# A change to a kernel

A Trainium2 kernel in raw Bass for eight cores. Each change is traced through the code before it is run; then its result is given, and at the end why.

## The inputs

From the reference program:

~~~python
kernel_name = 'mk_seq_postln_d2_jaxref_r8_5086c0'
~~~

The reference program's inputs, by name, type and shape, before any split over the cores:

~~~text
L0_attn_x: float32 [16, 256, 128]
L0_attn_log_A: float32 [128, 32]
L0_attn_B_w: float32 [32, 128]
L0_attn_B_b: float32 [32]
L0_attn_C_w: float32 [32, 128]
L0_attn_C_b: float32 [32]
L0_attn_D_skip: float32 [128]
L0_attn_dt_w: float32 [128, 128]
L0_attn_dt_b: float32 [128]
L0_ffn_w_freq_real: float32 [128, 128]
L0_ffn_w_freq_imag: float32 [128, 128]
L0_ffn_bias: float32 [128]
L1_attn_xk: float32 [4, 128, 128]
L1_attn_xv: float32 [4, 128, 128]
L1_attn_time_decay: float32 [128, 1]
L1_attn_time_first: float32 [128, 1]
L1_attn_time_mix_k: float32 [1, 1, 128]
L1_attn_time_mix_v: float32 [1, 1, 128]
L1_attn_time_mix_r: float32 [1, 1, 128]
L1_attn_Wk: float32 [128, 128]
L1_attn_Wv: float32 [128, 128]
L1_attn_Wr: float32 [128, 128]
L1_attn_Wo: float32 [128, 128]
L1_ffn_w_gate: float32 [352, 128]
L1_ffn_w_up: float32 [352, 128]
L1_ffn_w_down: float32 [128, 352]
~~~

## The kernel

This version passes the check below. Parts that the changes do not touch are left out, as marked.

~~~python
from contextlib import ExitStack
import numpy as np
import concourse.bass as bass
from concourse import mybir
F32 = mybir.dt.float32
BF16 = mybir.dt.bfloat16
ALU = mybir.AluOpType
ACT = mybir.ActivationFunctionType
AX = mybir.AxisListType
CORES = 8
P = 128
BATCH, SEQ = 16, 256
NSEQ = BATCH // CORES
T = NSEQ * SEQ
NT = T // P
TPS = SEQ // P
NST = 32
DL = P // NST
NG = P // DL
QD = P // 32
FF = 352
FCH = [(0, 128), (128, 128), (256, 96)]
NFT = len(FCH)
QB = 16
WGU = 2 * NFT * P
WQN = WGU + FF
LN_EPS = 1e-5
LN_SCALE = P ** -0.5
LN_SHIFT = (LN_EPS / P) ** 0.5
K_CLAMP, K_EPS = 60.0, 1e-8
X_STEPS = 7
SQ_SCALE = (2.0 ** 22 / 6.0) ** 0.5
SQ_BASE = 171.0 * 2.0 ** 15
TIE_DOWN = 1.0 + 2.0 ** -22
VEC_QUOTIENTS = (3,)
W_HALF, W_QUARTER = WQN // 2, WQN // 4
W_GRIDS = {7: 0, 8: 1, 13: 2, 15: 3}
W_SUMS = {14: 0, 16: 1, 17: 2, 18: 3}
W_DIFFS = {19: 0, 24: 1, 26: 2, 28: 3}
(V_DTB, V_BB, V_CB, V_D, V_DECAY, V_FIRST, V_MK, V_MV, V_MR, V_BIAS, V_LOGA) = range(11)
NV = V_LOGA + NG
F_DT = NV
F_ID4 = F_DT + P
F_S0 = F_ID4 + 32
F_BC = F_S0 + QD * DL
F_X = F_BC + 2 * NST
F_RED = F_X + T
F_ID = F_RED + 60
F_END = F_ID + P
F_SECOND = F_X + SEQ
(W_FR, W_FI, W_COS, W_SIN, W_NSIN, W_K, W_V, W_R, W_O, W_CEN, W_G) = range(11)
NW = W_CEN + 1
(C_LAM0, C_FIRST, C_LAM, C_EPS, C_D1, C_1MK, C_1MV, C_1MR) = range(8)
NGL = NG // QD
NF, NM = 2, 6
NB, NH = 4, 8
ITEMS = [((g, g + 1), s) for s in range(NSEQ) for g in range(0, NG, 2)]
NI = len(ITEMS)
N0 = NI // NSEQ
BATCHES = [[i, i + 1] for i in range(0, NI - 2, 2)] + [[NI - 2], [NI - 1]]
BATCH_OF = [b for b, items in enumerate(BATCHES) for _ in items]
B0 = BATCH_OF[N0 - 1] + 1
RED_LAG = 5
VEC_READS = (NI - 1,)
READ_COUNT = [sum(j not in VEC_READS for j in range(i + 1)) for i in range(NI)]
READ_COUNT_V = [sum(j in VEC_READS for j in range(i + 1)) for i in range(NI)]
DT_BANK, U_BANK = (0, 1), (2, 3, 4)
Y_BANK = (5, 6)
NU_BANK = len(U_BANK)
Z_BANK, B_BC, C_BC = 1, 7, 4
PREP_BANK = 7
UNITS = [(0, 0, TPS)] + [(1, t, 1) for t in range(TPS)]
NU = len(UNITS)
TILES_TO = [s * TPS + t0 + n for s, t0, n in UNITS]
UNIT_OF = [u for u, (_, _, n) in enumerate(UNITS) for _ in range(n)]
A_BANK, B_BANK = (7, 0, 2), (4, 1, 3)
V_BANK = (Y_BANK[0], Y_BANK[1], Y_BANK[0])
WG_BANK, WU_BANK, WD_BANK = B_BANK[1], B_BANK[2], A_BANK[0]
G_BANK, UP_BANK = (7, 4, 0, 2), (5, 6, 1, 3)
def build(nc, first_in, mats, wq_in, out):
    with ExitStack() as ctx:
        def sb(name, shape, dt=F32):
            return ctx.enter_context(nc.sbuf_tensor(name, shape, dt))
        def sem(name):
            return ctx.enter_context(nc.semaphore(name))
        def sems(name, n=NU):
            return [sem(f"{name}{i}") for i in range(n)]
        first = sb("first", [P, F_END])
        vec, w_dt, id4, w_bc = first[:, 0:NV], first[:, F_DT:F_DT + P], first[:, F_ID4:F_S0], first[:, F_BC:F_X]
        id_first = first[:, F_S0:F_BC]
        xt, red, ident = first[:, F_X:F_RED], first[:, F_RED:F_ID], first[:, F_ID:F_END]
# ... lines 92 to 132 left out
        def both(name, shape, dt=F32):
            return [sb(f"{name}{s}", shape, dt) for s in range(NSEQ)]
# ... lines 135 to 154 left out
        x3 = both("x3", [P, SEQ])
        xn = both("xn", [P, SEQ])
        xg = both("xg", [P, SEQ], BF16)
        xq = both("xq", [P, SEQ])
        xam = both("xam", [P, SEQ // QB])
        xsc = both("xsc", [P, SEQ // QB])
        xri = both("xri", [P, SEQ // QB])
        xqT = both("xqT", [P, SEQ])
        def tiles(name, shape, dt=F32):
            return [sb(f"{name}{t}", shape, dt) for t in range(NT)]
        hg = tiles("hg", [P, FF])
        hv = tiles("hv", [P, FF])
# ... lines 167 to 171 left out
        hqT = tiles("hqT", [P, len(FCH) * P])
# ... lines 173 to 175 left out
        bank = [ctx.enter_context(nc.psum_tensor(f"bank{i}", [P, T], F32)) for i in range(8)]
# ... lines 177 to 196 left out
        k_min = sem("key_clamped"); kc_ok = sem("key_exp"); kce_ok = sem("key_first")
        kv_ok = sem("key_value"); kve_ok = sem("key_value_first"); sk_ok = sem("key_scan")
        skv_ok = sem("key_value_scan"); wk_ok = sem("denominator"); wkv_ok = sem("numerator"); wkv0_ok = sem("numerator_vector"); o10_ok = sem("gated_numerator_vector")
        rec_ok = sem("denominator_inverse"); rec_half = sem("denominator_inverse_half"); th_ok = sem("gate_tanh"); o1_ok = sem("gated_numerator")
        oT_ok = sem("time_mix"); z3_mm = sem("time_mix_rows")
        sq3 = sem("norm3_squares"); rs3 = sem("norm3_rstd"); x3_ok = sem("x3_rows")
        xq_v = sems("x_quant_vector"); xg_ok = sems("x_grid"); hgrid_ok = sems("h_grid", NT); xq_tr = sem("x_quant_transposed"); xqT_ok = sem("x_quant_out")
        gu_mm = sems("gate_up", NT); hg_ok = sems("silu", NT); h_v = sems("h_quant_vector", NT)
        h_q = sems("h_quotient", NT); h_s = sems("h_scaled_back", NT); h_tr = sems("h_transposed", NT); hqT_ok = sems("h_transposed_out", NT)
        z4_mm = sems("ffn_rows", NT); sq4 = sems("norm4_squares", NT); rs4_ok = sems("norm4_rstd", NT)
        yo_ok = sems("out_rows", NT)
        def blocks(a):
            return a.rearrange("p (b e) -> p b e", e=QB)
        def spread(s):
            return s.unsqueeze(2).to_broadcast([P, s.shape[1], QB])
        def seqs(a):
            return a.rearrange("p (s t) -> p s t", s=NSEQ)
        def tile(a, i):
            return a[:, i * P:(i + 1) * P]
        def cols(u):
            _, t0, n = UNITS[u]
            return slice(t0 * P, (t0 + n) * P)
        def tiles_of(u):
            _, t0, n = UNITS[u]
            return range(t0, t0 + n)
        def seq_cols(s):
            return slice(s * SEQ, (s + 1) * SEQ)
        def slots(a, i):
            return a[:, seq_cols(ITEMS[i][1])].unsqueeze(1).to_broadcast([P, 2, SEQ])
        def x_quotient(u):
            c = cols(u)
            return bank[B_BANK[u]][:, 0:c.stop - c.start]
        def h_on_grid(t):
            return bank[UP_BANK[t]][:, 0:FF]
        def h_quotient(t):
            return h_on_grid(t) if t in VEC_QUOTIENTS else hn[t][:, :]
        block = ctx.enter_context(nc.Block())
        prepared = {}
        @block.sync
        def _(sp):
            sp.dma_start(first[:, 0:F_SECOND], first_in[:, 0:F_SECOND]).then_inc(s_first, 16)
            sp.dma_start(first[:, F_SECOND:], first_in[:, F_SECOND:]).then_inc(s_second, 16)
            sp.dma_start(wq[:, :], wq_in).then_inc(s_wq, 16)
            sp.dma_start(mat[:, W_FR:NW, :], mats[:, W_FR:NW, :]).then_inc(s_late, 16)
            for s in range(NSEQ):
                for j, (dt_done, u_done, n) in enumerate(((hi_dt, hi_u, 1), (hi_dt, hi_u, 2), (lo_dt, lo_u, 2))):
                    sp.wait_ge(dt_done, 2 * s + n)
                    sp.wait_ge(u_done, 2 * s + n)
                    for q in range(QD):
                        sp.dma_start(du3[32 * j:32 * j + 32, :, q, seq_cols(s)],
                                     part[32 * q:32 * q + 32, :, j, seq_cols(s)]).then_inc(moved, 16)
            for t in range(NT):
                sp.wait_ge(yo_ok[t], 1)
                sp.dma_start(out[t * P:(t + 1) * P, :], yo[t][:, :]).then_inc(s_out, 16)
            sp.wait_ge(s_out, 16 * NT)
        @block.gpsimd
        def _(pool):
            nc.gpsimd.memset(nhalf[:, :], -0.5).then_inc(g_prep, 1)
            nc.gpsimd.memset(shift[:, :], LN_SHIFT).then_inc(shift_ok, 1)
            nc.gpsimd.memset(base[:, :], SQ_BASE).then_inc(base_ok, 1)
            nc.gpsimd.memset(zeros[:, :], 0.0).then_inc(g_prep, 1)
            for s in range(NSEQ):
# ... lines 259 to 268 left out
            def lowest(s):
                c = seq_cols(s)
                for k, (hi, lo) in enumerate(((hi_dt, lo_dt), (hi_u, lo_u))):
                    pool.wait_ge(hi, 2 * s + 2)
                    pool.wait_ge(lo, 2 * s + 1)
                    nc.gpsimd.tensor_tensor(part[:, k, 2, c], rest[:, k, c], part[:, k, 1, c], ALU.subtract).then_inc(lo, 1)
            lowest(0)
            pool.wait_ge(c_ok, 1)
            def second_rest():
                c = seq_cols(1)
                for k, (whole, hi, lo) in enumerate(((dtt, hi_dt, lo_dt), (uu, hi_u, lo_u))):
                    pool.wait_ge(hi, 3)
                    nc.gpsimd.tensor_tensor(rest[:, k, c], whole[:, c], part[:, k, 0, c], ALU.subtract).then_inc(lo, 1)
            def second_dt_u():
                c = seq_cols(1)
                pool.wait_ge(sp_pos, 2)
                pool.wait_ge(sp_abs, 6)
                nc.gpsimd.tensor_tensor(dtt[:, c], pos[:, c], neg[:, c], ALU.add).then_inc(dt_ok, 1)
                pool.wait_ge(dt_ok, 2)
                pool.wait_ge(s_second, 16)
                nc.gpsimd.tensor_tensor(uu[:, c], dtt[:, c], xt[:, c], ALU.mult).then_inc(u_ok, 1)
            def read(i):
                if i == N0:
                    pool.wait_ge(c_ok, 2)
                pool.wait_ge(state_ok, i + 1)
                if i >= NH:
                    pool.wait_ge(red_ok, BATCH_OF[i - NH] + 1)
                nc.gpsimd.tensor_tensor(seqs(pp[i % NH][:, :]), seqs(hh[i % NH][:, :]), slots(crep, i),
                                        ALU.mult).then_inc(read_g, 1)
            def rsqrt(i, u, squares, done):
                s, t0, n = UNITS[u]
                w = slice(t0, t0 + n)
                pool.wait_ge(squares, TILES_TO[u])
                nc.gpsimd.tensor_tensor(rstd[s][:, i, w], ss[s][:, i, w], nhalf[:, w], ALU.pow).then_inc(done, 1)
            def numerator(u):
                s, c = UNITS[u][0], cols(u)
                pool.wait_ge(kve_ok, u + 1)
                pool.wait_ge(skv_ok, u + 1)
                nc.gpsimd.tensor_tensor(wkv[s][:, c], kve[s][:, c], skv[s][:, c], ALU.add).then_inc(wkv_ok, 1)
            def gated(u):
                s, c = UNITS[u][0], cols(u)
                pool.wait_ge(wkv_ok, u)
                pool.wait_ge(th_ok, 2 * u + 2)
                nc.gpsimd.tensor_tensor(o1[s][:, c], th[s][:, c], wkv[s][:, c], ALU.mult).then_inc(o1_ok, 1)
            def normalise_h(t):
                pool.wait_ge(h_v[t], 4)
                nc.gpsimd.tensor_tensor(blocks(hn[t][:, :]), blocks(hv[t][:, :]), spread(hri[t][:, :]),
                                        ALU.mult).then_inc(h_q[t], 1)
            def requantise_h(t):
                pool.wait_ge(h_v[t], 6)
                nc.gpsimd.tensor_tensor(blocks(hv[t][:, :]), blocks(hn[t][:, :]), spread(hsc[t][:, :]),
                                        ALU.mult).then_inc(h_s[t], 1)
            def weights_on_grid(q):
                c = slice(q * W_QUARTER, (q + 1) * W_QUARTER)
                pool.wait_ge(w_grid, 3 + q // 2)
                nc.gpsimd.tensor_tensor(wn[:, c], wn[:, c], wgrid[:, c], ALU.add).then_inc(w_pool, 1)
            def weights_rounded(q):
                c = slice(q * W_QUARTER, (q + 1) * W_QUARTER)
                pool.wait_ge(w_pool, 2 + q)
                nc.gpsimd.tensor_tensor(wn[:, c], wgrid[:, c], wn[:, c], ALU.subtract).then_inc(w_pool, 1)
            def back_on_scales(begin, end):
                c, b = slice(begin, end), slice(begin // QB, end // QB)
                pool.wait_ge(w_pool, 9)
                nc.gpsimd.tensor_tensor(blocks(wq[:, c]), blocks(wn[:, c]), spread(wsc[:, b]), ALU.mult).then_inc(w_pool, 1)
            def rsqrt4(t):
                pool.wait_ge(sq4[t], 1)
                nc.gpsimd.tensor_tensor(rs4[t][:, :], ss4[t][:, :], nhalf[:, 0:1], ALU.pow).then_inc(rs4_ok[t], 1)
# ... lines 336 to 377 left out
        def _(act):
            def step(ins, name):
                prepared[name] = len(prepared) + 1
                ins.then_inc(a_prep, 1)
# ... lines 382 to 384 left out
            def softplus(s):
                c = seq_cols(s)
                z = bank[PREP_BANK if s else Z_BANK][:, 0:SEQ]
                act.wait_ge(z_mm, s + 1)
                nc.scalar.activation(neg[:, c], z, ACT.Abs, bias=vec[:, V_DTB:V_DTB + 1]).then_inc(sp_abs, 1)
                act.wait_ge(sp_abs, 3 * s + 1)
                nc.scalar.activation(neg[:, c], neg[:, c], ACT.Exp, scale=-1.0).then_inc(sp_abs, 1)
                act.wait_ge(sp_abs, 3 * s + 2)
                nc.scalar.activation(neg[:, c], neg[:, c], ACT.Ln, bias=1.0).then_inc(sp_abs, 1)
# ... lines 394 to 396 left out
            def decay(i):
                act.wait_ge(dt_sp, i + 1)
                if i >= NB:
                    act.wait_ge(state_ok, i - NB + 1)
                a, dt = seqs(av[i % NB][:, :]), seqs(bank[DT_BANK[i % 2]][:, :])
                for k, g in enumerate(ITEMS[i][0]):
                    ins = nc.scalar.activation(a[:, k, 1:SEQ], dt[:, k, 1:SEQ], ACT.Exp, scale=asc[:, g:g + 1])
                ins.then_inc(decay_ok, 1)
            def split_high(s):
                c = seq_cols(s)
                act.wait_ge(dt_ok, s + 1)
                nc.scalar.activation(part[:, 0, 0, c], dtt[:, c], ACT.Copy).then_inc(hi_dt, 1)
                act.wait_ge(u_ok, s + 1)
                nc.scalar.activation(part[:, 1, 0, c], uu[:, c], ACT.Copy).then_inc(hi_u, 1)
            def split_middle(s):
                c = seq_cols(s)
                act.wait_ge(lo_dt, 2 * s + 1)
                nc.scalar.activation(part[:, 0, 1, c], rest[:, 0, c], ACT.Copy).then_inc(hi_dt, 1)
                act.wait_ge(lo_u, 2 * s + 1)
                nc.scalar.activation(part[:, 1, 1, c], rest[:, 1, c], ACT.Copy).then_inc(hi_u, 1)
            def first_c():
                act.wait_ge(c_mm, 1)
                nc.scalar.activation(crep[:, seq_cols(0)], bank[C_BC][:, 0:SEQ], ACT.Identity,
                                     bias=vec[:, V_CB:V_CB + 1]).then_inc(c_ok, 1)
            def second_b_c():
                c = seq_cols(1)
                act.wait_ge(c_mm, 2)
                nc.scalar.activation(brep[:, c], bank[PREP_BANK][:, 0:SEQ], ACT.Identity,
                                     bias=vec[:, V_BB:V_BB + 1]).then_inc(b_ok, 1)
                nc.scalar.activation(crep[:, c], bank[PREP_BANK][:, SEQ:T], ACT.Identity,
                                     bias=vec[:, V_CB:V_CB + 1]).then_inc(c_ok, 1)
# ... lines 428 to 471 left out
            def weights_grid(step_no):
                h = step_no % 2
                c = slice(h * W_HALF, (h + 1) * W_HALF)
                if step_no < 2:
                    act.wait_ge(w_pool, 1)
                    nc.scalar.activation(wgrid[:, c], wn[:, c], ACT.Square, scale=SQ_SCALE).then_inc(w_grid, 1)
                else:
                    act.wait_ge(w_grid, 1 + h)
                    act.wait_ge(base_ok, 1)
                    nc.scalar.activation(wgrid[:, c], wgrid[:, c], ACT.Identity, bias=base[:, :]).then_inc(w_grid, 1)
            def gate_weights():
                act.wait_ge(p_prep, 5)
                step(nc.scalar.activation(wgT[:, :], bank[WG_BANK][:, 0:FF], ACT.Copy, scale=TIE_DOWN ** -2), 'wgT')
            def up_weights():
                act.wait_ge(p_prep, 6)
                step(nc.scalar.activation(wuT[:, :], bank[WU_BANK][:, 0:FF], ACT.Copy, scale=TIE_DOWN ** -2), 'wuT')
            def down_weights():
                act.wait_ge(p_prep, 7)
                for j, (_, n) in enumerate(FCH):
                    step(nc.scalar.activation(wdT[0:n, j, :], bank[WD_BANK][0:n, j * P:(j + 1) * P], ACT.Copy,
                                              scale=TIE_DOWN ** -2), f'wdT {j}')
            def y_out(u):
                s, c = UNITS[u][0], cols(u)
                act.wait_ge(red_ok, (B0, len(BATCHES))[s])
                nc.scalar.activation(yT[s][:, c], bank[Y_BANK[s]][:, c], ACT.Copy).then_inc(y_sb, 1)
            def squares(i, u, src, done):
                s = UNITS[u][0]
                for k, t in enumerate(tiles_of(u)):
                    nc.scalar.activation(squared[:, i, s, t, :], src(k, t), ACT.Square, scale=LN_SCALE, bias=shift[:, :],
                                         accum_out=ss[s][:, i, t:t + 1]).then_inc(done, 1)
            def squares1(u):
                act.wait_ge(l1_mm, u + 1)
                squares(0, u, lambda k, t: bank[A_BANK[u]][:, 2 * k * P:(2 * k + 1) * P], sq1)
            def squares2(u):
                act.wait_ge(zc_ok, TILES_TO[u])
                squares(1, u, lambda k, t: zc[UNITS[u][0]][:, t, :], sq2)
            def x2_rows(u):
                s = UNITS[u][0]
                act.wait_ge(rs2, u + 1)
                for t in tiles_of(u):
                    nc.scalar.activation(x2[s][:, t, :], zc[s][:, t, :], ACT.Copy, scale=rstd[s][:, 1, t:t + 1]).then_inc(x2_ok, 1)
            def x2_out(u):
                s, c = UNITS[u][0], cols(u)
                act.wait_ge(x2_tr, u + 1)
                nc.scalar.activation(x2T[s][:, c.start + 1:c.stop + 1], bank[A_BANK[u]][:, 0:c.stop - c.start],
                                     ACT.Copy).then_inc(x2T_ok, 1)
            def key(u):
                s, c = UNITS[u][0], cols(u)
                act.wait_ge(k_min, u + 1)
                nc.scalar.activation(kc[s][:, c], kc[s][:, c], ACT.Exp).then_inc(kc_ok, 1)
            def key_first(u):
                s, c = UNITS[u][0], cols(u)
                act.wait_ge(kc_ok, u + 1)
                nc.scalar.activation(kce[s][:, c], kc[s][:, c], ACT.Identity, bias=cst[:, C_EPS:C_EPS + 1],
                                     scale=cst[:, C_FIRST:C_FIRST + 1]).then_inc(kce_ok, 1)
            def gate(u):
                s, c = UNITS[u][0], cols(u)
                act.wait_ge(r_mm, u + 1)
                nc.scalar.activation(th[s][:, c], bank[B_BANK[u]][:, 0:c.stop - c.start], ACT.Tanh, scale=0.5).then_inc(th_ok, 1)
                act.wait_ge(th_ok, 2 * u + 1)
                nc.scalar.activation(th[s][:, c], th[s][:, c], ACT.Identity, bias=1.0).then_inc(th_ok, 1)
            def key_value_first(u):
                s, c = UNITS[u][0], cols(u)
                act.wait_ge(kv_ok, u + 1)
                nc.scalar.activation(kve[s][:, c], kv[s][:, c], ACT.Copy, scale=cst[:, C_FIRST:C_FIRST + 1]).then_inc(kve_ok, 1)
            def squares3(u):
                act.wait_ge(z3_mm, u + 1)
                squares(2, u, lambda k, t: tile(bank[A_BANK[u]][:, :], k), sq3)
            def x3_rows(u):
                s = UNITS[u][0]
                act.wait_ge(rs3, u + 1)
                for k, t in enumerate(tiles_of(u)):
                    nc.scalar.activation(tile(x3[s][:, :], t), tile(bank[A_BANK[u]][:, :], k), ACT.Copy,
                                         scale=rstd[s][:, 2, t:t + 1]).then_inc(x3_ok, 1)
            def x_grid(u):
                s, c = UNITS[u][0], cols(u)
                act.wait_ge(xq_v[u], 4)
                nc.scalar.activation(xg[s][:, c], x_quotient(u), ACT.Square, scale=SQ_SCALE).then_inc(xg_ok[u], 1)
            def h_grid(t):
                act.wait_ge(h_q[t], 1)
                nc.scalar.activation(hgrid[t][:, :], h_quotient(t), ACT.Square, scale=SQ_SCALE).then_inc(hgrid_ok[t], 1)
            def xq_out(u):
                s, c = UNITS[u][0], cols(u)
                act.wait_ge(xq_tr, u + 1)
                nc.scalar.activation(xqT[s][:, c], bank[B_BANK[u]][:, SEQ:SEQ + c.stop - c.start], ACT.Copy).then_inc(xqT_ok, 1)
            def silu(t):
                act.wait_ge(gu_mm[t], 1)
                nc.scalar.activation(hg[t][:, :], bank[G_BANK[t]][:, 0:FF], ACT.Silu).then_inc(hg_ok[t], 1)
            def h_out(t):
                act.wait_ge(h_tr[t], 1)
                nc.scalar.activation(hqT[t][:, 0:2 * P], bank[UP_BANK[t]][:, 0:2 * P], ACT.Copy).then_inc(hqT_ok[t], 1)
                nc.scalar.activation(hqT[t][0:96, 2 * P:3 * P], bank[UP_BANK[t]][0:96, 2 * P:3 * P], ACT.Copy).then_inc(hqT_ok[t], 1)
            def squares4(t):
                s, i = divmod(t, TPS)
                act.wait_ge(z4_mm[t], 1)
                nc.scalar.activation(squared[:, 3, s, i, :], bank[G_BANK[t]][:, 0:P], ACT.Square, scale=LN_SCALE, bias=shift[:, :],
                                     accum_out=ss4[t][:, :]).then_inc(sq4[t], 1)
            def out_rows(t):
                act.wait_ge(rs4_ok[t], 1)
                nc.scalar.activation(yo[t][:, :], bank[G_BANK[t]][:, 0:P], ACT.Copy, scale=rs4[t][:, :]).then_inc(yo_ok[t], 1)
            act.wait_ge(shift_ok, 1)
            split_high(0)
# ... lines 574 to 619 left out
            key(2)
            key_first(2)
            key_value_first(2)
            gate(2)
            x3_rows(0)
            squares3(1)
            nc.scalar.preload_act_table_set("silu_and_others")
            x3_rows(1)
            squares3(2)
            x_grid(0)
            x3_rows(2)
            xq_out(0)
            x_grid(1)
            x_grid(2)
            silu(0)
            silu(1)
            xq_out(1)
            silu(2)
            h_grid(0)
            xq_out(2)
            h_grid(1)
            silu(3)
            h_out(0)
            h_grid(2)
            h_out(1)
            h_grid(3)
# ... lines 646 to 656 left out
        def _(dve):
# ... lines 658 to 662 left out
            def positive(s):
                c = seq_cols(s)
                dve.wait_ge(sp_abs, 3 * s + 1)
                nc.vector.tensor_scalar(pos[:, c], bank[PREP_BANK if s else Z_BANK][:, 0:SEQ], vec[:, V_DTB:V_DTB + 1], 0.0,
                                        ALU.add, ALU.max).then_inc(sp_pos, 1)
            def first_b():
                c = seq_cols(0)
                dve.wait_ge(b_mm, 1)
                nc.vector.tensor_scalar(brep[:, c], bank[B_BC][:, 0:SEQ], vec[:, V_BB:V_BB + 1], None,
                                        ALU.add).then_inc(b_ok, 1)
            def first_rest(k, whole, hi, lo):
                c = seq_cols(0)
                dve.wait_ge(hi, 1)
                nc.vector.tensor_tensor(rest[:, k, c], whole[:, c], part[:, k, 0, c], ALU.subtract).then_inc(lo, 1)
            def selectors_by_part():
                dve.wait_ge(s_second, 16)
                for j in range((NM - NF) // 2):
                    nc.vector.tensor_copy(selp[:, j, :, :, :], ident.rearrange("p (q d) -> p q d", q=QD)
                                          [:, :, DL * (j + 1):DL * (j + 2)].unsqueeze(3)
                                          .to_broadcast([P, QD, DL, NST])).then_inc(selp_v, 1)
            def first_dt_u():
                c = seq_cols(0)
                dve.wait_ge(sp_pos, 1)
                dve.wait_ge(sp_abs, 3)
                nc.vector.tensor_tensor(dtt[:, c], pos[:, c], neg[:, c], ALU.add).then_inc(dt_ok, 1)
                dve.wait_ge(dt_ok, 1)
                nc.vector.tensor_tensor(uu[:, c], dtt[:, c], xt[:, c], ALU.mult).then_inc(u_ok, 1)
            def weight_scales():
                dve.wait_ge(s_wq, 16)
                nc.vector.tensor_reduce(wam[:, :], blocks(wq[:, :]), AX.X, ALU.max,
                                        apply_absolute_value=True).then_inc(w_steps, 1)
                dve.wait_ge(w_steps, 1)
                nc.vector.tensor_scalar(wsc[:, :], wam[:, :], TIE_DOWN / 6.0, TIE_DOWN * 1e-12, ALU.mult, ALU.max).then_inc(w_steps, 1)
                dve.wait_ge(w_steps, 2)
                nc.vector.reciprocal(wri[:, :], wsc[:, :]).then_inc(w_steps, 1)
# ... lines 698 to 703 left out
            def drive(i):
                if i == 0:
                    dve.wait_ge(b_ok, 1)
                if i == N0:
                    dve.wait_ge(b_ok, 2)
                dve.wait_ge(u_sp, i + 1)
                driven = seqs(bank[U_BANK[i % NU_BANK]][:, :])
                nc.vector.tensor_tensor(driven, driven, slots(brep, i), ALU.mult).then_inc(drive_ok, 1)
            def scan(i):
                dve.wait_ge(drive_ok, i + 1)
                dve.wait_ge(decay_ok, i + 1)
                if i >= NH:
                    dve.wait_ge(read_g, READ_COUNT[i - NH])
                nc.vector.tensor_tensor_scan(hh[i % NH][:, :], av[i % NB][:, :], bank[U_BANK[i % NU_BANK]][:, :], 0.0,
                                             ALU.mult, ALU.add).then_inc(state_ok, 1)
            def read(i):
                dve.wait_ge(state_ok, i + 1)
                dve.wait_ge(c_ok, 1 if i < N0 else 2)
                if i >= NH:
                    dve.wait_ge(red_ok, BATCH_OF[i - NH] + 1)
                nc.vector.tensor_tensor(seqs(pp[i % NH][:, :]), seqs(hh[i % NH][:, :]), slots(crep, i),
                                        ALU.mult).then_inc(read_v, 1)
            def fourier_rows(u):
                s = UNITS[u][0]
                dve.wait_ge(rs1, u + 1)
                for k, t in enumerate(tiles_of(u)):
                    nc.vector.scalar_tensor_tensor(zc[s][:, t, :], bank[A_BANK[u]][:, (2 * k + 1) * P:(2 * k + 2) * P],
                                                   rstd[s][:, 0, t:t + 1], cb_rep[:, :], ALU.mult, ALU.add).then_inc(zc_ok, 1)
            def clamp(u):
                s, c = UNITS[u][0], cols(u)
                dve.wait_ge(k_mm, u + 1)
                nc.vector.tensor_scalar(kc[s][:, c], bank[A_BANK[u]][:, 0:c.stop - c.start], K_CLAMP, None,
                                        ALU.min).then_inc(k_min, 1)
            def decayed_sum(u, total, values, done):
                s, c = UNITS[u][0], cols(u)
                start = 0.0
                if c.start:
                    dve.wait_ge(done, u)
                    start = total[s][:, c.start:c.start + 1]
                nc.vector.tensor_tensor_scan(total[s][:, c.start + 1:c.stop + 1], lam_row[:, c], values[s][:, c], start,
                                             ALU.mult, ALU.add).then_inc(done, 1)
            def key_scan(u):
                dve.wait_ge(kc_ok, u + 1)
                decayed_sum(u, sk, kc, sk_ok)
            def key_value(u):
                s, c = UNITS[u][0], cols(u)
                dve.wait_ge(kc_ok, u + 1)
                dve.wait_ge(v_mm, u + 1)
                nc.vector.tensor_tensor(kv[s][:, c], kc[s][:, c], bank[V_BANK[u]][:, 0:c.stop - c.start],
                                        ALU.mult).then_inc(kv_ok, 1)
            def key_value_scan(u):
                dve.wait_ge(kv_ok, u + 1)
                decayed_sum(u, skv, kv, skv_ok)
            def denominator(u):
                s, c = UNITS[u][0], cols(u)
                dve.wait_ge(kce_ok, u + 1)
                dve.wait_ge(sk_ok, u + 1)
                nc.vector.tensor_tensor(wk[s][:, c], kce[s][:, c], sk[s][:, c], ALU.add).then_inc(wk_ok, 1)
            def first_half_inverse():
                dve.wait_ge(wk_ok, 1)
                nc.vector.reciprocal(rec[0][:, 0:P], wk[0][:, 0:P]).then_inc(rec_half, 1)
            def inverse(u):
                s, c = UNITS[u][0], cols(u) if u else slice(P, SEQ)
                dve.wait_ge(wk_ok, u + 1)
                nc.vector.reciprocal(rec[s][:, c], wk[s][:, c]).then_inc(rec_ok, 1)
            def first_numerator():
                dve.wait_ge(kve_ok, 1)
                dve.wait_ge(skv_ok, 1)
                nc.vector.tensor_tensor(wkv[0][:, :], kve[0][:, :], skv[0][:, 0:SEQ], ALU.add).then_inc(wkv0_ok, 1)
            def first_gated():
                dve.wait_ge(wkv0_ok, 1)
                dve.wait_ge(th_ok, 2)
                nc.vector.tensor_tensor(o1[0][:, :], th[0][:, :], wkv[0][:, :], ALU.mult).then_inc(o10_ok, 1)
            def time_mix(u):
                s, c = UNITS[u][0], cols(u)
                dve.wait_ge(rec_ok, u + 1)
                if u == 0:
                    dve.wait_ge(rec_half, 1)
                    dve.wait_ge(o10_ok, 1)
                else:
                    dve.wait_ge(o1_ok, u)
                nc.vector.tensor_tensor(oT[s][:, c], o1[s][:, c], rec[s][:, c], ALU.mult).then_inc(oT_ok, 1)
            def quantise_x(u, begin, end):
                s, c = UNITS[u][0], cols(u)
                b = slice(c.start // QB, c.stop // QB)
                for step in range(begin, end):
                    if step == 0:
                        dve.wait_ge(x3_ok, TILES_TO[u])
                    else:
                        dve.wait_ge(xq_v[u], step)
                    if step == 0:
                        ins = nc.vector.tensor_reduce(xam[s][:, b], blocks(x3[s][:, c]), AX.X, ALU.max,
                                                      apply_absolute_value=True)
                    if step == 1:
                        ins = nc.vector.tensor_scalar(xsc[s][:, b], xam[s][:, b], TIE_DOWN / 6.0, TIE_DOWN * 1e-12, ALU.mult, ALU.max)
                    if step == 2:
                        ins = nc.vector.reciprocal(xri[s][:, b], xsc[s][:, b])
                    if step == 3:
                        ins = nc.vector.tensor_tensor(blocks(x_quotient(u)), blocks(x3[s][:, c]), spread(xri[s][:, b]), ALU.mult)
                    if step == 4:
                        dve.wait_ge(xg_ok[u], 1)
                        ins = nc.vector.scalar_tensor_tensor(x_quotient(u), xg[s][:, c], SQ_BASE, x_quotient(u), ALU.add, ALU.add)
                    if step == 5:
                        ins = nc.vector.scalar_tensor_tensor(xn[s][:, c], xg[s][:, c], SQ_BASE, x_quotient(u), ALU.add, ALU.subtract)
                    if step == 6:
                        ins = nc.vector.tensor_tensor(blocks(xq[s][:, c]), blocks(xn[s][:, c]), spread(xsc[s][:, b]), ALU.mult)
                    ins.then_inc(xq_v[u], 1)
            def hidden(t, begin, end):
                for step in range(begin, end):
                    if step == 0:
                        dve.wait_ge(hg_ok[t], 1)
                        ins = nc.vector.tensor_tensor(hv[t][:, :], hg[t][:, :], bank[UP_BANK[t]][:, 0:FF], ALU.mult)
                    else:
                        dve.wait_ge(h_v[t], step)
                    if step == 1:
                        ins = nc.vector.tensor_reduce(ham[t][:, :], blocks(hv[t][:, :]), AX.X, ALU.max,
                                                      apply_absolute_value=True)
                    if step == 2:
                        ins = nc.vector.tensor_scalar(hsc[t][:, :], ham[t][:, :], TIE_DOWN / 6.0, TIE_DOWN * 1e-12, ALU.mult, ALU.max)
                    if step == 3:
                        ins = nc.vector.reciprocal(hri[t][:, :], hsc[t][:, :])
                    ins.then_inc(h_v[t], 1)
            def quotient_h(t):
                dve.wait_ge(h_v[t], 4)
                nc.vector.tensor_tensor(blocks(h_quotient(t)), blocks(hv[t][:, :]), spread(hri[t][:, :]),
                                        ALU.mult).then_inc(h_q[t], 1)
            def round_h(t):
                dve.wait_ge(hgrid_ok[t], 1)
                nc.vector.scalar_tensor_tensor(h_on_grid(t), hgrid[t][:, :], SQ_BASE, h_quotient(t), ALU.add,
                                               ALU.add).then_inc(h_v[t], 1)
                dve.wait_ge(h_v[t], 5)
                nc.vector.scalar_tensor_tensor(hn[t][:, :], hgrid[t][:, :], SQ_BASE, h_on_grid(t), ALU.add,
                                               ALU.subtract).then_inc(h_v[t], 1)
            def rescale_h(t):
                dve.wait_ge(h_v[t], 6)
                nc.vector.tensor_tensor(blocks(hv[t][:, :]), blocks(hn[t][:, :]), spread(hsc[t][:, :]),
                                        ALU.mult).then_inc(h_s[t], 1)
            dve.wait_ge(g_prep, 2 + 3 * NSEQ + NB)
            drive(0)
            scan(0)
            weight_scales()
            drive(1)
            for i in range(1, NI):
                if i + 1 < NI:
# ... lines 848 to 881 left out
            time_mix(1)
            inverse(2)
            time_mix(2)
            quantise_x(0, 0, 4)
            quantise_x(0, 4, X_STEPS)
            quantise_x(1, 0, 4)
            quantise_x(2, 0, 2)
            quantise_x(1, 4, 5)
            quantise_x(2, 2, 3)
            quantise_x(1, 5, 6)
            quantise_x(2, 3, 4)
            quantise_x(1, 6, X_STEPS)
            quantise_x(2, 4, X_STEPS)
            hidden(0, 0, 4)
            hidden(1, 0, 4)
            round_h(0)
            hidden(2, 0, 4)
            round_h(1)
            hidden(3, 0, 4)
            quotient_h(3)
            round_h(2)
            round_h(3)
            rescale_h(3)
        @block.tensor
        def _(pe):
            def mm(o, lhsT, rhs, start=True, stop=True, **kw):
                return nc.tensor.matmul(o, lhsT, rhs, start=start, stop=stop, **kw)
            pe.wait_ge(idle_ok, 1)
            for _ in range(14):
                mm(bank[Y_BANK[0]][:, 0:SEQ], idle[:, 0:P], idle[:, 0:SEQ])
# ... lines 912 to 959 left out
            def skip(s):
                pe.wait_ge(a_prep, prepared['diag'])
                pe.wait_ge(s_second, 16)
                mm(bank[Y_BANK[s]][:, 0:SEQ], diag[:, :], xt[:, s * SEQ:(s + 1) * SEQ], True, False,
                   skip_group_check=True)
# ... lines 965 to 978 left out
            def second_dt():
                pe.wait_ge(s_second, 16)
                pe.wait_ge(b_ok, 1)
                mm(bank[PREP_BANK][:, 0:SEQ], w_dt, xt[:, seq_cols(1)]).then_inc(z_mm, 1)
            def second_b_c():
                pe.wait_ge(sp_abs, 4)
                pe.wait_ge(sp_pos, 2)
                mm(bank[PREP_BANK][:, 0:SEQ], w_b, xt[:, seq_cols(1)]).then_inc(b_mm, 1)
                mm(bank[PREP_BANK][:, SEQ:T], w_c, xt[:, seq_cols(1)]).then_inc(c_mm, 1)
            def weights(o, parts, by=ident):
                for at, n, src, m in parts:
                    ins = mm(o[0:n, at:at + m], src, by[0:m, 0:m])
                ins.then_inc(p_prep, 1)
# ... lines 992 to 1017 left out
            def gate_up_transposes():
                pe.wait_ge(w_pool, 10)
                weights(bank[WG_BANK], [(f, P, wq[0:n, j * P:(j + 1) * P], n) for j, (f, n) in enumerate(FCH)])
                weights(bank[WU_BANK], [(f, P, wq[0:n, (NFT + j) * P:(NFT + j + 1) * P], n) for j, (f, n) in enumerate(FCH)])
            def down_transposes():
                pe.wait_ge(w_pool, 11)
                pe.wait_ge(k_min, 1)
                weights(bank[WD_BANK], [(j * P, n, wq[:, WGU + f:WGU + f + n], P) for j, (f, n) in enumerate(FCH)],
                        mat[:, W_CEN, :])
            def centred(u):
                s = UNITS[u][0]
                pe.wait_ge(y_sb, u + 1)
                if u == 0:
                    pe.wait_ge(a_prep, prepared['woc'])
                for k, t in enumerate(tiles_of(u)):
                    ins = mm(bank[A_BANK[u]][:, 2 * k * P:(2 * k + 2) * P], tile(yT[s][:, :], t),
                             mat[:, W_CEN:W_G + 1, :].rearrange("p a d -> p (a d)"))
                ins.then_inc(l1_mm, 1)
            def x2_transpose(u):
                s = UNITS[u][0]
                pe.wait_ge(x2_ok, TILES_TO[u])
                for k, t in enumerate(tiles_of(u)):
                    ins = nc.tensor.transpose(tile(bank[A_BANK[u]][:, :], k), x2[s][:, t, :], ident)
                ins.then_inc(x2_tr, 1)
            def product(i, o, u, done):
                s, c = UNITS[u][0], cols(u)
                mm(o, wmix[:, 2 * i, :], x2T[s][:, c.start + 1:c.stop + 1], True, False)
                mm(o, wmix[:, 2 * i + 1, :], x2T[s][:, c], False, True).then_inc(done, 1)
            def value_product(u):
                c = cols(u)
                pe.wait_ge(x2T_ok, u + 1)
                if u == 1:
                    pe.wait_ge(y_sb, NU)
                if u == 2:
                    pe.wait_ge(kv_ok, 1)
                product(1, bank[V_BANK[u]][:, 0:c.stop - c.start], u, v_mm)
            def key_product(u):
                c = cols(u)
                pe.wait_ge(x2T_ok, u + 1)
                product(0, bank[A_BANK[u]][:, 0:c.stop - c.start], u, k_mm)
            def gate_product(u):
                c = cols(u)
                if u == 0:
                    pe.wait_ge(state_ok, NI - 2)
                else:
                    pe.wait_ge(a_prep, prepared['wgT' if u == 1 else 'wuT'])
                product(2, bank[B_BANK[u]][:, 0:c.stop - c.start], u, r_mm)
            def keep_warm(n, b):
                for _ in range(n):
                    mm(bank[b][:, :], idle[:, 0:P], idle[:, :])
            def time_mix_rows(u):
                s = UNITS[u][0]
                pe.wait_ge(kv_ok, u + 1)
                if u == 0:
                    pe.wait_ge(a_prep, len(prepared))
                for k, t in enumerate(tiles_of(u)):
                    o = tile(bank[A_BANK[u]][:, :], k)
                    mm(o, x2T[s][:, 1 + t * P:1 + (t + 1) * P], mat[:, W_CEN, :], True, False)
                    if k == 0:
                        pe.wait_ge(oT_ok, u + 1)
                    ins = mm(o, tile(oT[s][:, :], t), woc[:, :], False, True)
                ins.then_inc(z3_mm, 1)
            def xq_transpose(u):
                s = UNITS[u][0]
                pe.wait_ge(xq_v[u], X_STEPS)
                for k, t in enumerate(tiles_of(u)):
                    ins = nc.tensor.transpose(bank[B_BANK[u]][:, SEQ + k * P:SEQ + (k + 1) * P], tile(xq[s][:, :], t), ident)
                ins.then_inc(xq_tr, 1)
            def gate_up(t):
                s, i = divmod(t, TPS)
                pe.wait_ge(xqT_ok, UNIT_OF[t] + 1)
                mm(bank[G_BANK[t]][:, 0:FF], tile(xqT[s][:, :], i), wgT[:, :])
                mm(bank[UP_BANK[t]][:, 0:FF], tile(xqT[s][:, :], i), wuT[:, :]).then_inc(gu_mm[t], 1)
            def h_transpose(t):
                pe.wait_ge(h_s[t], 1)
                for j, (f, n) in enumerate(FCH):
                    ins = nc.tensor.transpose(bank[UP_BANK[t]][0:n, j * P:(j + 1) * P], hv[t][:, f:f + n], ident)
                ins.then_inc(h_tr[t], 1)
            def down(t):
                s, i = divmod(t, TPS)
                o = bank[G_BANK[t]][:, 0:P]
                pe.wait_ge(hg_ok[t], 1)
                mm(o, ident, tile(x3[s][:, :], i), True, False)
                pe.wait_ge(hqT_ok[t], 2)
                for j, (f, n) in enumerate(FCH):
                    ins = mm(o, hqT[t][0:n, j * P:(j + 1) * P], wdT[0:n, j, :], False, j == len(FCH) - 1)
                ins.then_inc(z4_mm[t], 1)
            summed = 0
            for i in range(NI):
# ... lines 1107 to 1145 left out
            xq_transpose(0)
            keep_warm(2, V_BANK[1])
            gate_up(0)
            gate_up(1)
            xq_transpose(1)
            gate_up(2)
            xq_transpose(2)
            gate_up(3)
            pe.wait_ge(h_v[0], 1)
            keep_warm(6, G_BANK[0])
            h_transpose(0)
            pe.wait_ge(h_v[1], 1)
            keep_warm(5, G_BANK[1])
            h_transpose(1)
            down(0)
            down(1)
            keep_warm(5, UP_BANK[0])
            h_transpose(2)
            keep_warm(2, UP_BANK[0])
            h_transpose(3)
            down(2)
            down(3)
def constants():
    i = np.arange(P)
    ang = 2.0 * np.pi * ((i[:, None] * i[None, :]) % P) / P
    cos, sin = np.cos(ang), np.sin(ang)
    centre = np.eye(P) - 1.0 / P
    red = np.zeros((DL, NST, 60), np.float32)
    for dl in range(DL):
        red[dl, :, 28 + dl] = 1.0
    id4 = np.tile(np.eye(32, dtype=np.float32), (QD, 1))
    id4[3 * 32:] = 0.0
    f = lambda a: a.astype(np.float32)
    return f(np.eye(P)), f(centre), f(cos), f(sin), f(-sin), id4, red.reshape(P, 60)
def layout(v):
    ident, centre, cos, sin, nsin, id4, red = constants()
    a = lambda n: np.asarray(v[n])
    col = lambda n: a(n).reshape(-1, 1)
    rep = lambda n: np.tile(a(n).reshape(-1, 1), (DL, 1))
# ... lines 1185 to 1200 left out
def kernel(**inputs):
# ... lines 1202 to 1208 left out
    ins = {n: nc.dram_tensor(n, v.shape, mybir.dt.from_np(v.dtype), kind="ExternalInput").ap() for n, v in maps[0].items()}
    out = nc.dram_tensor("out_rows", (T, P), F32, kind="ExternalOutput").ap()
# ... lines 1211 to 1214 left out
~~~

## The check

Each version is built for the chip and then run in the instruction-level simulator with its race detector on. The run must end, and the outputs must be finite and agree with the reference within bounds. A version can fail by a data race, a semaphore race, a deadlock, NaN or inf, wrong values, a read of memory that it has not written, or a refusal by the build. The simulator fills memory that was never written with NaN and refuses most reads of bytes that still belong to an earlier tile.

## Change 1, to the kernel above

~~~diff
--- before.py
+++ after.py
@@ -200,7 +200,7 @@
         rec_ok = sem("denominator_inverse"); rec_half = sem("denominator_inverse_half"); th_ok = sem("gate_tanh"); o1_ok = sem("gated_numerator")
         oT_ok = sem("time_mix"); z3_mm = sem("time_mix_rows")
         sq3 = sem("norm3_squares"); rs3 = sem("norm3_rstd"); x3_ok = sem("x3_rows")
-        xq_v = sems("x_quant_vector"); xg_ok = sems("x_grid"); hgrid_ok = sems("h_grid", NT); xq_tr = sem("x_quant_transposed"); xqT_ok = sem("x_quant_out")
+        xq_v = sems("x_quant_vector", NSEQ); xg_ok = sems("x_grid", NSEQ); hgrid_ok = sems("h_grid", NT); xq_tr = sem("x_quant_transposed"); xqT_ok = sem("x_quant_out")
         gu_mm = sems("gate_up", NT); hg_ok = sems("silu", NT); h_v = sems("h_quant_vector", NT)
         h_q = sems("h_quotient", NT); h_s = sems("h_scaled_back", NT); h_tr = sems("h_transposed", NT); hqT_ok = sems("h_transposed_out", NT)
         z4_mm = sems("ffn_rows", NT); sq4 = sems("norm4_squares", NT); rs4_ok = sems("norm4_rstd", NT)
@@ -223,9 +223,8 @@
             return slice(s * SEQ, (s + 1) * SEQ)
         def slots(a, i):
             return a[:, seq_cols(ITEMS[i][1])].unsqueeze(1).to_broadcast([P, 2, SEQ])
-        def x_quotient(u):
-            c = cols(u)
-            return bank[B_BANK[u]][:, 0:c.stop - c.start]
+        def x_quotient(s):
+            return bank[B_BANK[s]][:, 0:SEQ]
         def h_on_grid(t):
             return bank[UP_BANK[t]][:, 0:FF]
         def h_quotient(t):
@@ -543,24 +542,23 @@
                 for k, t in enumerate(tiles_of(u)):
                     nc.scalar.activation(tile(x3[s][:, :], t), tile(bank[A_BANK[u]][:, :], k), ACT.Copy,
                                          scale=rstd[s][:, 2, t:t + 1]).then_inc(x3_ok, 1)
-            def x_grid(u):
-                s, c = UNITS[u][0], cols(u)
-                act.wait_ge(xq_v[u], 4)
-                nc.scalar.activation(xg[s][:, c], x_quotient(u), ACT.Square, scale=SQ_SCALE).then_inc(xg_ok[u], 1)
+            def x_grid(s):
+                act.wait_ge(xq_v[s], 4)
+                nc.scalar.activation(xg[s][:, :], x_quotient(s), ACT.Square, scale=SQ_SCALE).then_inc(xg_ok[s], 1)
             def h_grid(t):
                 act.wait_ge(h_q[t], 1)
                 nc.scalar.activation(hgrid[t][:, :], h_quotient(t), ACT.Square, scale=SQ_SCALE).then_inc(hgrid_ok[t], 1)
-            def xq_out(u):
-                s, c = UNITS[u][0], cols(u)
-                act.wait_ge(xq_tr, u + 1)
-                nc.scalar.activation(xqT[s][:, c], bank[B_BANK[u]][:, SEQ:SEQ + c.stop - c.start], ACT.Copy).then_inc(xqT_ok, 1)
+            def xq_out(s):
+                act.wait_ge(xq_tr, s + 1)
+                nc.scalar.activation(xqT[s][:, :], bank[B_BANK[s]][:, SEQ:T], ACT.Copy).then_inc(xqT_ok, 1)
             def silu(t):
                 act.wait_ge(gu_mm[t], 1)
                 nc.scalar.activation(hg[t][:, :], bank[G_BANK[t]][:, 0:FF], ACT.Silu).then_inc(hg_ok[t], 1)
             def h_out(t):
                 act.wait_ge(h_tr[t], 1)
                 nc.scalar.activation(hqT[t][:, 0:2 * P], bank[UP_BANK[t]][:, 0:2 * P], ACT.Copy).then_inc(hqT_ok[t], 1)
-                nc.scalar.activation(hqT[t][0:96, 2 * P:3 * P], bank[UP_BANK[t]][0:96, 2 * P:3 * P], ACT.Copy).then_inc(hqT_ok[t], 1)
+                if t < NT - 1:
+                    nc.scalar.activation(hqT[t][0:96, 2 * P:3 * P], bank[UP_BANK[t]][0:96, 2 * P:3 * P], ACT.Copy).then_inc(hqT_ok[t], 1)
             def squares4(t):
                 s, i = divmod(t, TPS)
                 act.wait_ge(z4_mm[t], 1)
@@ -623,20 +621,18 @@
             gate(2)
             x3_rows(0)
             squares3(1)
-            nc.scalar.preload_act_table_set("silu_and_others")
             x3_rows(1)
             squares3(2)
             x_grid(0)
             x3_rows(2)
+            nc.scalar.preload_act_table_set("silu_and_others")
             xq_out(0)
             x_grid(1)
-            x_grid(2)
             silu(0)
             silu(1)
             xq_out(1)
+            h_grid(0)
             silu(2)
-            h_grid(0)
-            xq_out(2)
             h_grid(1)
             silu(3)
             h_out(0)
@@ -783,14 +779,13 @@
                 else:
                     dve.wait_ge(o1_ok, u)
                 nc.vector.tensor_tensor(oT[s][:, c], o1[s][:, c], rec[s][:, c], ALU.mult).then_inc(oT_ok, 1)
-            def quantise_x(u, begin, end):
-                s, c = UNITS[u][0], cols(u)
-                b = slice(c.start // QB, c.stop // QB)
+            def quantise_x(s, begin, end):
+                c, b = slice(0, SEQ), slice(0, SEQ // QB)
                 for step in range(begin, end):
                     if step == 0:
-                        dve.wait_ge(x3_ok, TILES_TO[u])
+                        dve.wait_ge(x3_ok, (s + 1) * TPS)
                     else:
-                        dve.wait_ge(xq_v[u], step)
+                        dve.wait_ge(xq_v[s], step)
                     if step == 0:
                         ins = nc.vector.tensor_reduce(xam[s][:, b], blocks(x3[s][:, c]), AX.X, ALU.max,
                                                       apply_absolute_value=True)
@@ -799,15 +794,15 @@
                     if step == 2:
                         ins = nc.vector.reciprocal(xri[s][:, b], xsc[s][:, b])
                     if step == 3:
-                        ins = nc.vector.tensor_tensor(blocks(x_quotient(u)), blocks(x3[s][:, c]), spread(xri[s][:, b]), ALU.mult)
+                        ins = nc.vector.tensor_tensor(blocks(x_quotient(s)), blocks(x3[s][:, c]), spread(xri[s][:, b]), ALU.mult)
                     if step == 4:
-                        dve.wait_ge(xg_ok[u], 1)
-                        ins = nc.vector.scalar_tensor_tensor(x_quotient(u), xg[s][:, c], SQ_BASE, x_quotient(u), ALU.add, ALU.add)
+                        dve.wait_ge(xg_ok[s], 1)
+                        ins = nc.vector.scalar_tensor_tensor(x_quotient(s), xg[s][:, c], SQ_BASE, x_quotient(s), ALU.add, ALU.add)
                     if step == 5:
-                        ins = nc.vector.scalar_tensor_tensor(xn[s][:, c], xg[s][:, c], SQ_BASE, x_quotient(u), ALU.add, ALU.subtract)
+                        ins = nc.vector.scalar_tensor_tensor(xn[s][:, c], xg[s][:, c], SQ_BASE, x_quotient(s), ALU.add, ALU.subtract)
                     if step == 6:
                         ins = nc.vector.tensor_tensor(blocks(xq[s][:, c]), blocks(xn[s][:, c]), spread(xsc[s][:, b]), ALU.mult)
-                    ins.then_inc(xq_v[u], 1)
+                    ins.then_inc(xq_v[s], 1)
             def hidden(t, begin, end):
                 for step in range(begin, end):
                     if step == 0:
@@ -838,6 +833,9 @@
                 dve.wait_ge(h_v[t], 6)
                 nc.vector.tensor_tensor(blocks(hv[t][:, :]), blocks(hn[t][:, :]), spread(hsc[t][:, :]),
                                         ALU.mult).then_inc(h_s[t], 1)
+            def last_h_out(t):
+                dve.wait_ge(h_tr[t], 1)
+                nc.vector.tensor_copy(hqT[t][0:96, 2 * P:3 * P], bank[UP_BANK[t]][0:96, 2 * P:3 * P]).then_inc(hqT_ok[t], 1)
             dve.wait_ge(g_prep, 2 + 3 * NSEQ + NB)
             drive(0)
             scan(0)
@@ -885,13 +883,7 @@
             quantise_x(0, 0, 4)
             quantise_x(0, 4, X_STEPS)
             quantise_x(1, 0, 4)
-            quantise_x(2, 0, 2)
-            quantise_x(1, 4, 5)
-            quantise_x(2, 2, 3)
-            quantise_x(1, 5, 6)
-            quantise_x(2, 3, 4)
-            quantise_x(1, 6, X_STEPS)
-            quantise_x(2, 4, X_STEPS)
+            quantise_x(1, 4, X_STEPS)
             hidden(0, 0, 4)
             hidden(1, 0, 4)
             round_h(0)
@@ -902,6 +894,7 @@
             round_h(2)
             round_h(3)
             rescale_h(3)
+            last_h_out(3)
         @block.tensor
         def _(pe):
             def mm(o, lhsT, rhs, start=True, stop=True, **kw):
@@ -1077,15 +1070,14 @@
                         pe.wait_ge(oT_ok, u + 1)
                     ins = mm(o, tile(oT[s][:, :], t), woc[:, :], False, True)
                 ins.then_inc(z3_mm, 1)
-            def xq_transpose(u):
-                s = UNITS[u][0]
-                pe.wait_ge(xq_v[u], X_STEPS)
-                for k, t in enumerate(tiles_of(u)):
-                    ins = nc.tensor.transpose(bank[B_BANK[u]][:, SEQ + k * P:SEQ + (k + 1) * P], tile(xq[s][:, :], t), ident)
+            def xq_transpose(s):
+                pe.wait_ge(xq_v[s], X_STEPS)
+                for k, t in enumerate(range(TPS)):
+                    ins = nc.tensor.transpose(bank[B_BANK[s]][:, SEQ + k * P:SEQ + (k + 1) * P], tile(xq[s][:, :], t), ident)
                 ins.then_inc(xq_tr, 1)
             def gate_up(t):
                 s, i = divmod(t, TPS)
-                pe.wait_ge(xqT_ok, UNIT_OF[t] + 1)
+                pe.wait_ge(xqT_ok, s + 1)
                 mm(bank[G_BANK[t]][:, 0:FF], tile(xqT[s][:, :], i), wgT[:, :])
                 mm(bank[UP_BANK[t]][:, 0:FF], tile(xqT[s][:, :], i), wuT[:, :]).then_inc(gu_mm[t], 1)
             def h_transpose(t):
@@ -1093,11 +1085,12 @@
                 for j, (f, n) in enumerate(FCH):
                     ins = nc.tensor.transpose(bank[UP_BANK[t]][0:n, j * P:(j + 1) * P], hv[t][:, f:f + n], ident)
                 ins.then_inc(h_tr[t], 1)
+            def down_residual(t):
+                s, i = divmod(t, TPS)
+                pe.wait_ge(hg_ok[t], 1)
+                mm(bank[G_BANK[t]][:, 0:P], ident, tile(x3[s][:, :], i), True, False)
             def down(t):
-                s, i = divmod(t, TPS)
                 o = bank[G_BANK[t]][:, 0:P]
-                pe.wait_ge(hg_ok[t], 1)
-                mm(o, ident, tile(x3[s][:, :], i), True, False)
                 pe.wait_ge(hqT_ok[t], 2)
                 for j, (f, n) in enumerate(FCH):
                     ins = mm(o, hqT[t][0:n, j * P:(j + 1) * P], wdT[0:n, j, :], False, j == len(FCH) - 1)
@@ -1149,7 +1142,6 @@
             gate_up(1)
             xq_transpose(1)
             gate_up(2)
-            xq_transpose(2)
             gate_up(3)
             pe.wait_ge(h_v[0], 1)
             keep_warm(6, G_BANK[0])
@@ -1157,11 +1149,14 @@
             pe.wait_ge(h_v[1], 1)
             keep_warm(5, G_BANK[1])
             h_transpose(1)
+            down_residual(0)
             down(0)
+            down_residual(1)
             down(1)
-            keep_warm(5, UP_BANK[0])
+            keep_warm(4, UP_BANK[0])
             h_transpose(2)
-            keep_warm(2, UP_BANK[0])
+            down_residual(2)
+            down_residual(3)
             h_transpose(3)
             down(2)
             down(3)
~~~

### Trace

1. Hunks in order.
- `xq_v`, `xg_ok` shrink from `NU` = 3 semaphores to `NSEQ` = 2.
- `x_quotient(s)` becomes `bank[B_BANK[s]][:, 0:SEQ]`: banks 4 and 1. Bank 3 is no longer used for it.
- ACT: `x_grid(s)` and `xq_out(s)` go per sequence. `h_out(t)` drops its second copy for t = 3.
- ACT order: the silu table preload moves after `x3_rows(2)`. `x_grid(2)` and `xq_out(2)` go. `h_grid(0)` moves before `silu(2)`.
- DVE: `quantise_x(s, ...)` goes per sequence, and its interleaved calls become `quantise_x(1, 4, X_STEPS)`.
- DVE: new `last_h_out(t)` reads bank `UP_BANK[3]` = 3, writes `hqT[3]` and increments `hqT_ok[3]`.
- PE: `xq_transpose(s)` and `gate_up` wait per sequence. `down` is split into `down_residual` and `down`. `keep_warm` 5 becomes 4, and another call of 2 is removed.

2. Semaphore lengths. Printed indices of `xq_v` and `xg_ok` are now 0 and 1 only. The order of Pool's late calls and ACT's tail is left out, and so are some PE and DVE lines, so no claim is made for those.

3. `quantise_x`, s = 0. Step 0 waits `x3_ok >= 2`, and `x3_rows(0)` gives 2. For s = 1 the wait is `x3_ok >= 4`: `x3_rows(1)` gives the third and `x3_rows(2)` the fourth. Columns 0:256 of `x3[1]` are then complete. Slice `b` is 0:16, which matches `SEQ // QB` = 16. Steps 1 to 6 wait `xq_v[s] >= step`, and only step k−1 can supply value k. At s = 1 the count after `quantise_x(1, 0, 4)` is 4, which meets `act.wait_ge(xq_v[s], 4)`. After the second call it is 7 = `X_STEPS`.

4. Could bank 1 still be in use when step 3 writes `bank[1][:, 0:256]`? Its last reader is `gate(1)`, the Tanh on `B_BANK[1]`. That gives `th_ok`, which Pool's `gated` waits for. From there the chain runs `o1_ok`, `time_mix`, `oT_ok`, `time_mix_rows`, `z3_mm`, `squares3`, the `rs3` wait of `x3_rows`, then `x3_ok`. DVE waits for 4 of those, so the bank is free. Steps 4 and 5 take one PSUM input and one SBUF input (`xg`), which respects the limit of one PSUM tensor input. ACT reads bank 1 between `xq_v[1]` = 4 and `xg_ok[1]` = 1, and DVE waits for `xg_ok[s]` before touching it again.

5. `xq_transpose(1)` writes `bank[1][:, 256:384]` and `[:, 384:512]`, ending at 512 fp32, exactly the bank. It waits `xq_v[1] >= 7`, past the last DVE read at step 5. `xq_tr` reaches 2, and `xq_out(1)` copies `SEQ:T` = 256:512 into all 256 columns of `xqT[1]`. `xqT_ok` becomes 2.

6. `gate_up(2)` and `gate_up(3)` wait `xqT_ok >= 2`. `gate_up(2)` writes banks 0 and 1. The ACT read of bank 1 has completed, and `x3_rows(1)`, which reads bank 0, precedes `x3_ok` = 4. `gate_up(3)` writes banks 2 and 3. `x3_rows(2)`, which reads bank 2, is the fourth `x3_ok`. Bank 3's last reader is `gate(2)`, ahead of `z3_mm` = 3 by the chain of step 4. No overlap arises.

7. Can the ACT reorder deadlock? ACT now runs `x_grid(1)`, `silu(0)`, `silu(1)`, `xq_out(1)`, `h_grid(0)`, `silu(2)`. `h_grid(0)` needs `h_q[0]`, from Pool's `normalise_h(0)`, which needs `h_v[0] >= 4`. DVE runs `hidden(0, 0, 4)` right after `quantise_x(1, 4, X_STEPS)`. That needs `xg_ok[1]` and `hg_ok[0]`, both issued earlier on ACT. On the PE, `xq_transpose(1)` follows `gate_up(1)`, which waits only for `xqT_ok` 1. Nothing in the printed part of this chain needs `silu(2)`.

8. Table preload. `x_grid(0)` (Square) and `x3_rows` (Copy) now run before the silu preload. `squares3` already runs Square and Copy is filler, so the set active there serves both. Silu itself comes after the preload.

9. `down_residual`. For t = 0 and 1 the instruction order matches the old `down`. For t = 2 and 3, banks 0 and 2 are opened with `start=True` after `hg_ok[t] >= 1`, so the Silu read of that bank has finished. Next comes `h_transpose(3)` into bank 3. A start flag clears only its own bank, by the Trainium skill's PSUM page, so the open groups in banks 0 and 2 survive. `down(2)` and `down(3)` continue with `False`. `keep_warm(4, UP_BANK[0])` writes bank 5 after `down(0)` waited for both `hqT_ok[0]` increments, so that bank has been evacuated.

10. Counts on `hqT_ok[3]`. `h_out(3)` now gives 1 and `last_h_out(3)` gives 1, and `down(3)` waits for 2. Both are needed, so no partial meeting is possible. The destinations are disjoint: ACT writes `hqT[3][:, 0:256]`, DVE writes `hqT[3][0:96, 256:384]`. The source columns 256:384 on partitions 0:96 were written by the j = 2 transpose before `h_tr[3]`. `tensor_copy` PSUM to SBUF is legal on DVE. `last_h_out` is last on DVE, after `rescale_h(3)`, whose `h_s[3]` releases `h_transpose(3)`, so it cannot block its own producer.

11. What orders the two readers of bank 3? ACT: `act.wait_ge(h_tr[t], 1)`, then `bank[UP_BANK[t]][:, 0:2 * P]`. DVE: `dve.wait_ge(h_tr[t], 1)`, then `bank[UP_BANK[t]][0:96, 2 * P:3 * P]`. With t = 3 both are bank 3, over partitions 0 to 127 and 0 to 95, sharing quadrants 0 to 2. Both are released by the same single increment from the PE. Neither waits for the other: `hqT_ok[3]` is waited for only by the PE in the printed code. The columns are disjoint, but the Trainium skill's PSUM page says ScalarE and VectorE in the same bank and quadrant at once collide, reads against reads and disjoint columns included. It asks for a semaphore guard by bank.

12. Might ACT's place in its queue separate them? ACT's tail is left out. ACT could arrive late because of other work, but lateness is not an order; no printed wait makes one follow the other. The kernel elsewhere guards this very case. `positive(s)` reads the same z bank as the Abs of `softplus(s)`, and waits `sp_abs >= 3 * s + 1`, though it uses nothing that Abs writes. `brep` of sequence 1 likewise waits for `c_mm` 2, past the PE's last write to that bank. The new DVE read has no such guard.

13. Neighbours of `last_h_out(3)` on DVE: `rescale_h(3)` reads `hn` and `hsc` and writes `hv[3]`, which `h_transpose(3)` waits for through `h_s[3]`. No bytes are shared with the copy. The earlier `round_h(3)` reads of bank 3 end before `h_v[3]` = 6.

14. Weighing. The merged quantisation, its counts, the banks and the PE reordering all close. One access stays open: the unordered ACT and DVE reads of bank 3 after `h_tr[3]`. The data reads are disjoint and the values would be right if no collision is charged, so the forecast depends on the bank rule being applied to two reads. By that rule the first failure is a PSUM bank conflict at `last_h_out(3)` against `h_out(3)`.

Verdict before the run: it fails with a data race (chance of passing: 42 in 100).

### Result

The version failed with a data race.

~~~text
PsumBankConflict: PSUM bank conflict (core 0): Activation READ(bank3) and the earlier DVE READ(bank3) both use PSUM bank 3, partitions 0-31, and nothing orders them: the earlier instruction is DVE instruction #149 and engine Activation is only synchronized with DVE instructions through #148.
Prior Instruction I-1018 : DVE TensorCopy wait:S[h_transposed3]>=1 out=[dt.float32@hqT3_set+256:[[384, 96], [1, 128]]] in=[dt.float32@bank3_set+256:[[512, 96], [1, 128]]]  update:S[h_transposed_out3]++1
Current Instruction I-632 : ACT Activation wait:S[h_transposed3]>=1 out=[dt.float32@hqT3_set:[[384, 128], [1, 256]]] in=[dt.float32@bank3_set:[[512, 128], [1, 256]], 0, 1, 0] func=ActivationFunctionType.Copy  update:S[h_transposed_out3]++1
~~~

## Trying a fix

Step 11 found it: I-1018 is `last_h_out(3)`, I-632 `h_out(3)`; both read bank 3 after `h_transposed3` >= 1, and Activation is synchronized only through DVE #148, not #149. DVE must wait for ACT's increment of `hqT_ok[3]`; being last there, it delays no producer.

~~~diff
--- before.py
+++ after.py
@@ -836,4 +836,5 @@
             def last_h_out(t):
                 dve.wait_ge(h_tr[t], 1)
+                dve.wait_ge(hqT_ok[t], 1)
                 nc.vector.tensor_copy(hqT[t][0:96, 2 * P:3 * P], bank[UP_BANK[t]][0:96, 2 * P:3 * P]).then_inc(hqT_ok[t], 1)
             dve.wait_ge(g_prep, 2 + 3 * NSEQ + NB)
~~~

The first count of `hqT_ok[3]` can only be ACT's, since DVE's own increment follows the wait, so the two bank 3 reads become ordered. The PE still gets its 2. A cycle would need ACT to wait for `down(3)` before `h_out(3)`, which is unlikely, since the message shows `h_out(3)` running. The remaining risk is a second fault in the left-out tail or the final values. Chance of passing: 92 in 100.

The patched version passed the check.

The run confirms that ordering the two reads cures the fault, untried on a chip. Not "DVE must wait": ACT waiting for DVE's count would also order them. Nor "delays no producer": `last_h_out(3)` itself produces a count that `down(3)` needs. The cycle, which the forecast called "unlikely" over left-out lines, is ruled out: `down(3)` needs ACT's count as well, so an ACT wait for it before `h_out(3)` would have stopped ACT without the patch too, yet the message shows `h_out(3)` running. The two copies' overlap is given up; the merged quantisation and early `down_residual` calls stay.

## Why change 1 failed

The deciding rule goes by PSUM bank and 32-partition quadrant, not by address. The Trainium skill's PSUM page counts ScalarE-read against VectorE-read as a collision, even at disjoint columns. Before the change both copies sat in ACT's one queue, which protected them.

A chip would be harmed whenever the two reads overlap: the page reports `PSUM_COLLISION` and mostly wrong data for colliding readers. The overlap itself is not run.

The trace in hindsight. The forecast of a data race was right. Step 11 decided it and holds, and the result settles the doubt left in step 14, whether the bank rule is applied to two reads. Step 12 holds too: ACT's place in its queue gave no order.

Steps 2 and 12 note left-out lines, and step 11's claim about `hqT_ok[3]` covers the printed code only. No second fault was named. The patched version keeps the merged quantisation, the ACT reorder and the early `down_residual` calls, so the check accepts the outcome of what steps 3 to 10 argued, though it does not prove each argument.

To carry over. When one of two PSUM copies moves from ScalarE to VectorE, check that waits order the two wherever they share a bank and a quadrant; disjoint columns do not separate them. An order in either direction will do, direct or through other waits, and so will a different bank or different quadrants.
